# A change to a kernel

A Trainium2 kernel in raw Bass. Each change is traced through the code before it is run; then its result is given, and at the end why.

## The inputs

The reference program's inputs, by name, type and shape:

~~~text
x: float32 [3125, 256]
src: int32 [50000]
dst: int32 [50000]
edge_weight: float32 [50000]
L0_gnn_W_self: float32 [3, 256, 256]
L0_gnn_W_neigh: float32 [3, 256, 256]
L0_gnn_bias: float32 [3, 256]
L0_ffn_Wg: float32 [256, 8]
L0_ffn_bg: float32 [8]
L0_ffn_bias: float32 [8]
L0_ffn_W1: float32 [8, 256, 512]
L0_ffn_b1: float32 [8, 512]
L0_ffn_W2: float32 [8, 512, 256]
L0_ffn_b2: float32 [8, 256]
L1_gnn_W1: float32 [256, 256]
L1_gnn_b1: float32 [256]
L1_gnn_W2: float32 [512, 256]
L1_gnn_b2: float32 [256]
L1_gnn_Wl: float32 [512, 256]
L1_gnn_bl: float32 [256]
L1_gnn_root_idx: int32 [128]
L1_ffn_router_w1: float32 [256, 128]
L1_ffn_router_b1: float32 [128]
L1_ffn_router_w2: float32 [128, 6]
L1_ffn_router_b2: float32 [6]
L1_ffn_expert_w1: float32 [6, 256, 256]
L1_ffn_expert_b1: float32 [6, 256]
L1_ffn_expert_w2: float32 [6, 256, 256]
L1_ffn_expert_b2: float32 [6, 256]
L1_ffn_expert_w3: float32 [6, 256, 256]
L1_ffn_expert_b3: float32 [6, 256]
L2_gnn_W: float32 [256, 256]
L2_gnn_att_src: float32 [1, 4, 64]
L2_gnn_att_dst: float32 [1, 4, 64]
L2_gnn_bias: float32 [256]
L2_ffn_router_w: float32 [32, 256]
L2_ffn_router_b: float32 [32]
L2_ffn_W1: float32 [32, 256, 64]
L2_ffn_b1: float32 [32, 64]
L2_ffn_W2: float32 [32, 64, 256]
L2_ffn_b2: float32 [32, 256]
L3_gnn_theta_w: float32 [256, 256]
L3_gnn_theta_b: float32 [256]
L3_gnn_phi_w: float32 [256, 256]
L3_gnn_phi_b: float32 [256]
L3_ffn_sW1: float32 [256, 256]
L3_ffn_sb1: float32 [256]
L3_ffn_sW2: float32 [256, 128]
L3_ffn_sb2: float32 [128]
L3_ffn_sW3: float32 [128, 256]
L3_ffn_sb3: float32 [256]
L3_ffn_eW1: float32 [4, 256, 128]
L3_ffn_eb1: float32 [4, 128]
L3_ffn_eW2: float32 [4, 128, 64]
L3_ffn_eb2: float32 [4, 64]
L3_ffn_eW3: float32 [4, 64, 256]
L3_ffn_eb3: float32 [4, 256]
L3_ffn_gW: float32 [256, 4]
L3_ffn_gb: float32 [4]
~~~

## The kernel

This version passes the check below. Parts that the changes do not touch are left out, as marked.

~~~python
import concourse.bass as bass
import numpy as np
from concourse import mybir
from contextlib import ExitStack
F32, I32, U32, U16, BF16 = mybir.dt.float32, mybir.dt.int32, mybir.dt.uint32, mybir.dt.uint16, mybir.dt.bfloat16
ALU = mybir.AluOpType
ACT = mybir.ActivationFunctionType
AX = mybir.AxisListType.X
N, E, D = 3125, 50000, 256
NB, BLOCKS = 125, 25
TE = 128
GT = 4
# ... lines 13 to 16 left out
RT = RG * GT
GW = 260
HEADS, HD = 4, 64
YW = GW + HEADS
# ... lines 21 to 30 left out
NO_EDGE = TILES * TE
# ... lines 32 to 40 left out
def clear(nc, signals):
    with nc.Block() as block:
        @block.gpsimd
        def _(pool):
            for s in signals.by_name.values():
# ... lines 46 to 57 stand in the diff
        rows = take(4 * wide).rearrange("p (n c j) -> p n c j", n=4, j=TE)
        nxt_f = cut(take(wide))
        bar = cut(take(wide // 2).bitcast(BF16))
# ... lines 61 to 71 stand in the diff
        coefficients = take(2 * STEP)[0:1].rearrange("p (n i) -> p n i", n=2)
        parts = take(2 * BLOCKS * STEP)[0:1].rearrange("p (n d i) -> p n d i", n=2, i=STEP)
        words = take(BLOCKS)[0:1]
# ... lines 75 to 81 stand in the diff
        chosen = take(4 * VISITS_SHOWN * GT).rearrange("p (c v) -> p c v", c=4)
        DST, SRC, WGT, LAST = range(4)
        def in_rows(eng, tile, dram, shift, signal):
            for c in range(3):
                at = shift + c * 128 * TE
                eng.dma_start(tile[:, c, :], dram[at:at + 128 * TE].rearrange("(p j) -> p j", j=TE)).then_inc(signal, 16)
            at = shift + 3 * 128 * TE
            full = (E - at) // TE
            eng.dma_start(tile[0:full, 3, :], dram[at:at + full * TE].rearrange("(p j) -> p j", j=TE)).then_inc(signal, 16)
            at += full * TE
            eng.dma_start(tile[full:full + 1, 3, 0:E - at], dram[at:E].rearrange("(p j) -> p j", p=1)).then_inc(signal, 16)
        block = ctx.enter_context(nc.Block())
        @block.gpsimd
        def _(pool):
            pool.memset(m.ident[:, :], 0.0).then_inc(S("ident0"), 1)
            pool.wait_ge(S("ident0"), 1)
            pool.affine_select(out=m.ident[:, :], in_=m.ident[:, :], compare_op=ALU.not_equal, fill=1.0, base=0,
                               pattern=[[-1, 128]], channel_multiplier=1).then_inc(S("ident"), 1)
            pool.iota(m.iota[:, :], pattern=[[1, 128]], base=0, channel_multiplier=0,
                      allow_small_or_imprecise_dtypes=True).then_inc(S("iota"), 1)
            pool.iota(m.nodes[:, :], pattern=[[NB, BLOCKS]], base=0, channel_multiplier=1,
                      allow_small_or_imprecise_dtypes=True).then_inc(S("nodes"), 1)
            pool.iota(lanes, pattern=[[128, 4]], base=0, channel_multiplier=1,
# ... lines 105 to 110 stand in the diff
            pool.affine_select(out=sp, in_=sp, compare_op=ALU.not_equal, fill=1.0, base=0,
# ... lines 112 to 117 stand in the diff
            in_rows(sp, src_i, a["src"], 0, S("src_in"))
            in_rows(sp, rows[:, WGT], a["edge_weight"], 0, S("wgt_in"))
            sp.wait_ge(S("src_16"), 2)
            for n in range(2):
                for c, full in enumerate([128, 128, 128, 8]):
                    at = c * 128 * TE
                    sp.dma_start(m.src_rows[n, at:at + full * TE].rearrange("(p j) -> p j", j=TE), src_16[0:full, n, c, :])\
# ... lines 125 to 128 left out
            sp.wait_ge(S("bar"), 2)
            sp.dma_start(m.bars[0:1].rearrange("(p j) -> p j", p=1), bar0[0:1, 0:1]).then_inc(S("bars_out"), 16)
            for c in range(3):
                at = 1 + c * 128 * TE
                sp.dma_start(m.bars[at:at + 128 * TE].rearrange("(p j) -> p j", j=TE), bar[:, c, :]).then_inc(S("bars_out"), 16)
# ... lines 134 to 139 stand in the diff
            nc.vector.memset(nxt_i[:, :, :], N - 1 - NOWHERE).then_inc(S("filled"), 1)
            nc.vector.memset(src_i[:, :, :], N - 1).then_inc(S("filled"), 1)
            nc.vector.memset(rows[:, WGT], 0.0).then_inc(S("filled"), 1)
            nc.vector.memset(empty, LOWEST).then_inc(S("empty"), 1)
# ... lines 144 to 146 left out
            nc.vector.memset(m.ones[:, :], 1.0).then_inc(S("ones"), 1)
            nc.vector.memset(m.eps[:, :], 1e-5).then_inc(S("ones"), 1)
            nc.vector.memset(m.turns[:, :], 1).then_inc(S("glo0"), 1)
            nc.vector.memset(m.fr[:, :], 0).then_inc(S("glo0"), 1)
            nc.vector.memset(one_row[:, :], 1.0).then_inc(S("glo0"), 1)
            for n, factors in enumerate([[1.0 - 4096.0] + [-4096.0 * 2 ** i for i in range(3)] + [4096.0 * 8],
# ... lines 153 to 158 stand in the diff
            nc.vector.tensor_scalar(nxt_f[:, :, :], nxt_i[:, :, :], -1.0, float(N - 1), ALU.mult, ALU.add).then_inc(S("nxt_f"), 1)
            dve.wait_ge(S("src_in"), 80)
            nc.vector.tensor_scalar(rows[:, SRC], src_i[:, :, :], -1.0, float(N - 1), ALU.mult, ALU.add).then_inc(S("src_f"), 1)
            dve.wait_ge(S("src_f"), 1)
# ... lines 163 to 165 left out
            nc.vector.tensor_scalar(src_hi[:, :, :], src_i[:, :, :], 7, None, ALU.arith_shift_right).then_inc(S("src_parts"), 1)
            dve.wait_ge(S("src_parts"), 2)
            nc.vector.tensor_copy(src_16[:, 0], src_lo[:, :, :]).then_inc(S("src_16"), 1)
            nc.vector.tensor_copy(src_16[:, 1], src_hi[:, :, :]).then_inc(S("src_16"), 1)
            dve.wait_ge(S("dst_f"), 1)
            dve.wait_ge(S("nxt_f"), 1)
# ... lines 172 to 193 stand in the diff
            c.link(nc.vector.tensor_tensor_scan(ready[:, :], begun[:, 1:25], begun[:, 1:25], float(STEP), ALU.max, ALU.max))
            c.link(nc.vector.scalar_tensor_tensor(ready[:, :], m.iota[0:1, 0:24], float(STEP), ready[:, :], ALU.mult, ALU.add))
            c.link(nc.vector.tensor_scalar(begun[:, 1:25], ready[:, :], float(STEP), None, ALU.add))
            c.link(nc.vector.tensor_scalar(begun[:, 0:1], need[:, 0:1], float(STEP), None, ALU.max))
# ... lines 198 to 201 left out
            c.link(nc.vector.tensor_scalar(after[:, 0:23], ready[:, 1:24], float(VISITS), 65536.0, ALU.min, ALU.mult))
            c.link(nc.vector.tensor_tensor(begun[:, 0:24], begun[:, 0:24], after[:, :], ALU.add))
            c.link(nc.vector.tensor_copy(turns[:, 0:24, 0], begun[:, 0:24]))
            c.link(nc.vector.tensor_copy(in_turn[:, OPENING], m.iota[0:1, 0:STEP]))
            c.link(nc.vector.tensor_tensor(in_turn[:, 0:24], ready[:, :].unsqueeze(2).to_broadcast([1, 24, STEP]),
# ... lines 207 to 218 stand in the diff
            dve.wait_ge(S("coefficients"), 2 * STEP)
            every = VISITS_MAX + BLOCKS * STEP
            nc.vector.tensor_scalar(over[0:25, 0:every], m.bank[6][0:25, 0:every], ends[0:25, 1:2], None, ALU.is_ge).then_inc(S("over"), 1)
            nc.vector.tensor_scalar(over[0:25, every:NUMBERS], m.bank[6][0:25, every:NUMBERS], ends[0:25, 0:1], None, ALU.is_ge)\
                .then_inc(S("over"), 1)
            dve.wait_ge(S("ended"), 1)
            c = Chain(dve, S("visit_steps"), 0, VISIT_ROWS + 3)
# ... lines 226 to 232 left out
            c.link(nc.vector.tensor_tensor(number[:, 0:every], number[:, 0:every], ended[:, 0:every], ALU.subtract))
            c.link(nc.vector.tensor_scalar(number[:, 0:every], number[:, 0:every], float(GROUPS - 1), None, ALU.min))
            c.link(nc.vector.scalar_tensor_tensor(by_tile(tile_row), of_visits(number), float(GT),
# ... lines 236 to 247 left out
            c = Chain(dve, S("word_steps"), 0, 8)
            c.link(nc.vector.tensor_tensor(late(parts[:, 1]), late(by_turn(number)), early(by_turn(number)), ALU.subtract))
# ... lines 250 to 259 left out
                dve.wait_ge(S("columns"), n + 1)
                nc.vector.tensor_copy(out[:, :], m.bank[bank][:, 0:TILES]).then_inc(S("columns_out"), 1)
            for n, (out, bank) in enumerate([(m.node_v, 1), (m.weight_v, 3)]):
                dve.wait_ge(S("columns_v"), n + 1)
# ... lines 264 to 277 stand in the diff
                    t = nc.tensor.transpose(m.bank[1 + n][:, c * 128:(c + 1) * 128], rows[:, n, c, :], m.ident[:, :])
                t.then_inc(S("columns"), 1)
            pe.wait_ge(S("numbers"), 1)
            nc.tensor.matmul(m.bank[6][0:25, 0:NUMBERS], one_row[:, 0:25], number, start=True, stop=True).then_inc(S("numbers_across"), 1)
            pe.wait_ge(S("over"), 2)
            nc.tensor.matmul(m.bank[7][0:1, 0:NUMBERS], m.ones[0:25, :], over[0:25, :], start=True, stop=True).then_inc(S("ended"), 1)
            pe.wait_ge(S("visit_steps"), VISIT_ROWS)
            nc.tensor.matmul(m.bank[0][:, 0:VISITS_SHOWN * GT], one_row, tile_row, start=True, stop=True).then_inc(S("tiles_across"), 1)
            for n, bank, signal, count in [(DST, 1, "dst_f", 1), (WGT, 3, "wgt_in", 80)]:
                pe.wait_ge(S(signal), count)
# ... lines 288 to 291 left out
                if n == DST:
# ... lines 293 to 295 left out
class Chain:
    def __init__(self, eng, signal, t, steps):
        self.eng, self.counter, self.t, self.steps, self.done = eng, signal, t, steps, 0
    def link(self, ins):
        self.done += 1
        ins.then_inc(self.counter, 1)
        self.eng.wait_ge(self.counter, self.t * self.steps + self.done)
    def end(self):
        assert self.done == self.steps, (self.done, self.steps)
def norm_stats(nc, m, S, dve, t, rows, name="norm"):
    c = Chain(dve, S(name + "_steps"), t, 2)
    dve.sem_inc(S("turn"), 1)
    c.link(nc.vector.bn_stats(m.st[:, :], rows))
    dve.sem_inc(S("turn"), 1)
    c.link(nc.vector.bn_aggr(m.mv[:, :], m.st[:, :]))
    c.end()
def norm_rows(nc, m, S, dve, t, rows, name="norm", to=None, free=()):
# ... lines 313 to 315 left out
    to = m.xn if to is None else to
    nc.vector.tensor_scalar(to[:, :], rows, m.mv[:, 0:1], m.rs[:, :], ALU.subtract, ALU.mult).then_inc(S(name + "_xn"), 1)
def norm_dve(nc, m, S, dve, t, rows, name="norm"):
    norm_stats(nc, m, S, dve, t, rows, name)
    norm_rows(nc, m, S, dve, t, rows, name)
def norm_act(nc, m, S, act, t, name="norm"):
    act.wait_ge(S(name + "_steps"), t * 2 + 2)
    nc.scalar.activation(m.ln[:, :], m.mv[:, 1:2], ACT.Ln, bias=m.eps[:, :]).then_inc(S(name + "_ln"), 1)
    act.wait_ge(S(name + "_ln"), t + 1)
    nc.scalar.activation(m.rs[:, :], m.ln[:, :], ACT.Exp, scale=-0.5).then_inc(S(name + "_rs"), 1)
def turn_pe(nc, m, S, pe, t, name="norm", of=None):
    xn = m.xn if of is None else of
    pe.wait_ge(S(name + "_xn"), t + 1)
    nc.tensor.transpose(m.bank[3][:, 0:NB], xn[:, 0:128], m.ident[0:NB, 0:NB])
    nc.tensor.transpose(m.bank[3][:, NB:2 * NB], xn[:, 128:256], m.ident[0:NB, 0:NB]).then_inc(S(name + "_turned"), 1)
def turn_act(nc, m, S, act, t, name="norm", to=None, primed=0):
    to = m.xt if to is None else to
    act.wait_ge(S(name + "_turned"), t + (1 + primed))
    nc.scalar.copy(to[:, :, :], m.bank[3][:, 0:2 * NB].rearrange("p (k n) -> p k n", k=2)).then_inc(S(name + "_xt"), 1)
def product(nc, out, xt, w, signal):
    k = w.shape[1]
    for j in range(k):
        last = nc.tensor.matmul(out, xt[:, j, :], w[:, j, :], start=(j == 0), stop=(j == k - 1))
    last.then_inc(signal, 1)
def first_store(act, m, S, signals=("stored",)):
    for i, signal in enumerate(signals):
        act.dma_start(m.primer[i:i + 1, 0:1], m.ident[0:1, 0:1]).then_inc(S(signal), 16)
def store_act(nc, m, S, act, t, psum, width, table, signal, per_block=1):
    act.wait_ge(S(signal), t + 1)
    act.wait_ge(S("stored"), t * 16 * per_block + 16)
    nc.scalar.copy(m.stage[:, 0:width], psum).then_inc(S("stage"), 1)
    act.wait_ge(S("stage"), t + 2)
    act.dma_start(table[bass.ds(t * NB, NB), :], m.stage[:, 0:width]).then_inc(S("stored"), 16)
def router_steps(experts, softmax, top):
    return 1 + (5 if softmax else 0) + (9 if top == 2 else 3) + (2 if experts < 8 else 0)
def router_start(nc, m, S, dve, t, logits, bias, experts, softmax, top, logits_read=None):
    c = Chain(dve, S("router_steps"), t, router_steps(experts, softmax, top))
    wide = max(experts, 8)
# ... lines 354 to 358 left out
    if logits_read:
        dve.sem_inc(S(logits_read), 1)
    if softmax:
        dve.sem_inc(S("turn"), 1)
# ... lines 363 to 365 left out
def router_pick(nc, m, S, dve, t, c, experts, softmax, top):
    wide, pick = max(experts, 8), m.lg
# ... lines 368 to 373 left out
    dve.sem_inc(S("turn"), 1)
    c.link(nc.vector.max(m.v8[:, :], pick[:, 0:wide]))
    dve.sem_inc(S("turn"), 1)
# ... lines 377 to 394 left out
    nc.vector.tensor_tensor(m.c[:, 0:experts], m.c1[:, 0:experts], m.c2[:, 0:experts], ALU.add).then_inc(S("weights"), 1)
# ... lines 396 to 400 left out
def router_exp(nc, m, S, act, t, experts):
    act.wait_ge(S("router_steps"), t * router_steps(experts, True, 2) + (2 if experts < 8 else 0) + 3)
    nc.scalar.activation(m.ex[:, 0:experts], m.lg[:, 0:experts], ACT.Exp, bias=m.neg[:, :]).then_inc(S("router_exp"), 1)
def router_exp2(nc, m, S, act, t, experts, softmax):
    act.wait_ge(S("router_steps"), t * router_steps(experts, softmax, 2) + (2 if experts < 8 else 0) + (10 if softmax else 5))
    nc.scalar.activation(m.e2[:, :], m.d12[:, :], ACT.Exp).then_inc(S("router_exp2"), 1)
def router_turned_act(nc, m, S, act, t, experts):
    act.wait_ge(S("weights_turned"), t + 1)
    nc.scalar.copy(m.ct[0:experts, :], m.bank[3][0:experts, 256:256 + NB]).then_inc(S("ct"), 1)
def router_pe(nc, m, S, pe, t, experts):
    pe.wait_ge(S("weights"), t + 1)
    nc.tensor.transpose(m.bank[3][0:experts, 256:256 + NB], m.c[:, 0:experts], m.ident[0:NB, 0:NB])\
        .then_inc(S("weights_turned"), 1)
class Loads:
    def __init__(self, pairs, ahead=False):
        self.pairs, self.count, self.flag = pairs, len(pairs), "loaded_ahead" if ahead else "loaded"
    def one(self, sp, S, n):
        out, in_ = self.pairs[n]
        sp.dma_start(out, in_, allow_slow_non_contiguous=True).then_inc(S(self.flag), 16)
    def __call__(self, sp, S):
        for n in range(self.count):
# ... lines 422 to 480 stand in the diff
        S = Signals(ctx, nc, name)
        row, turned = m.scratch[:, 0:D], m.scratch[:, D:D + 256].rearrange("p (k n) -> p k n", k=2)
        soft = m.scratch[:, 2 * D:3 * D]
        rows_before = m.root_count
# ... lines 485 to 487 left out
        def _(sp):
            loads(sp, S)
            sp.dma_start(m.root_in[:, :], root_idx[0:1].partition_broadcast(128)).then_inc(S("root_in"), 16)
            sp.wait_ge(S("loaded"), 16 * loads.count)
            sp.wait_ge(S("root_in"), 16)
        @block.vector
        def _(dve):
            dve.wait_ge(S("root_in"), 16)
            nc.vector.tensor_scalar(m.root_in[:, :], m.root_in[:, :], N - 1, None, ALU.min).then_inc(S("root_found"), 1)
            dve.wait_ge(S("root_found"), 1)
            nc.vector.tensor_scalar(m.root[:, :], m.root_in[:, :], -1.0, float(N - 1), ALU.mult, ALU.add).then_inc(S("root"), 1)
# ... lines 499 to 503 left out
            else:
                nc.vector.tensor_tensor(out, m.bank[6][0:NB, 0:D], bias, ALU.add).then_inc(S("out"), 1)
# ... lines 506 to 512 left out
        def _(act):
            act.wait_ge(S("turned"), 1)
            nc.scalar.copy(turned, m.bank[3][:, 0:256].rearrange("p (k n) -> p k n", k=2)).then_inc(S("turned_in"), 1)
        @block.tensor
        def _(pe):
            pe.wait_ge(S("soft"), 1)
            nc.tensor.transpose(m.bank[3][:, 0:128], soft[:, 0:128], m.ident[:, :])
            nc.tensor.transpose(m.bank[3][:, 128:256], soft[:, 128:256], m.ident[:, :]).then_inc(S("turned"), 1)
            pe.wait_ge(S("turned_in"), 1)
            pe.wait_ge(S("loaded"), 16 * loads.count)
# ... lines 523 to 526 left out
def loaded(eng, S, loads):
    eng.wait_ge(S(loads.flag), 16 * loads.count)
def table_act(nc, m, S, act, t, table, rows, signal, ahead=0, stored="stored"):
    act.wait_ge(S(signal), t + (1 + ahead))
    act.dma_start(table[bass.ds(t * NB, NB), :], rows).then_inc(S(stored), 16)
def attention_weights(nc, m, logit_table, expert_loads):
    ctx = ExitStack()
    with ctx:
        S = Signals(ctx, nc, "attweights")
        rows, small, turned = Arena(m.rows, RT * GW), Arena(m.sel_flat, 4 * GT * NB), Arena(m.ht_flat, 4 * 4 * NB)
        take = small.take
        wide = GT * TE
# ... lines 539 to 543 left out
        table, rest = take(100), take(100)
# ... lines 545 to 549 left out
        counts, upto, before, total = (take(BLOCKS)[0:NB] for _ in range(4))
# ... lines 551 to 576 left out
        own = heads_at(m.own[0:NB, 0:BLOCKS * 2 * HEADS])
# ... lines 578 to 586 left out
        def _(pool):
            pool.iota(lane_i, pattern=[[0, 1]], base=0, channel_multiplier=1).then_inc(S("lane"), 1)
            pool.wait_ge(S("slots"), 1)
            for h in range(HEADS):
                for d in range(BLOCKS):
                    pool.indirect_dma_start(out=m.firsts, out_offset=bass.IndirectOffsetOnAxis(ap=slot_i[:, h, d:d + 1], axis=0),
                                            in_=own[:, d, 0, h:h + 1], in_offset=None).then_inc(S("scattered"), 16)
        @block.sync
        def _(sp):
            sp.wait_ge(S("table0"), 1)
            sp.dma_start(table[:, 0:96].rearrange("p (t h) -> p t h", h=HEADS),
                         logit_table[0:24 * 128, :].rearrange("(t p) h -> p t h", p=128)).then_inc(S("table"), 16)
            sp.dma_start(table[0:N - 24 * 128, 96:100], logit_table[24 * 128:N, :]).then_inc(S("table"), 16)
# ... lines 600 to 622 left out
        def _(dve):
            nc.vector.memset(table, 0.0).then_inc(S("table0"), 1)
# ... lines 625 to 627 left out
            nc.vector.tensor_scalar(until, m.iota[0:NB, 0:NB], m.nodes[:, 0:1], None, ALU.is_ge).then_inc(S("counted"), 1)
# ... lines 629 to 653 left out
            nc.vector.tensor_scalar(m.ends[:, :], upto, float(NO_EDGE), None, ALU.add).then_inc(S("slots"), 1)
# ... lines 655 to 664 left out
            dve.wait_ge(S("table"), 32)
# ... lines 666 to 831 left out
class Experts:
    def __init__(self, count, layers, out, out_chunks):
        self.count, self.layers, self.out, self.out_chunks = count, layers, out, out_chunks
# ... lines 835 to 876 left out
    def act(self, nc, m, S, act, t, jobs):
        n = len(self.hidden)
        for (e, layer), i in self.hidden.items():
# ... lines 880 to 882 left out
            _, c_out, _, bias = self.layers[layer]
# ... lines 884 to 899 left out
def flow_pass(nc, m, name, table, kind, first, tile, last, weighted=False, sp_loads=(), in_between=None, stores={}, dve_first=None, dve_ready=None,
              primes=(), sums=None, accs=None):
    ctx = ExitStack()
    with ctx:
        S = Signals(ctx, nc, name)
# ... lines 905 to 907 left out
        arrived, before = m.arrived, m.arrived_count
# ... lines 909 to 948 left out
                    pool.sem_inc(S("turn"), 1)
# ... lines 950 to 952 left out
                        pool.sem_inc(S("turn"), 1)
# ... lines 954 to 1151 left out
def sage_pass(nc, m, name, table, next_table, w_table, w_self, bias, degrees, sums, loads=None):
    z = lambda t: sums[:, bass.ds(t * YW, GW)]
    of_y = lambda t: m.y[:, bass.ds(t * YW, D)]
    def close_dve(dve, S, t):
        if degrees:
            c = Chain(dve, S("degree_steps"), t, 5)
            at, count = bass.ds(t, 1), z(t)[:, D:D + 1]
# ... lines 1159 to 1177 left out
        nc.vector.tensor_tensor(of_y(t), m.bank[7][0:NB, 0:D], bias, ALU.add).then_inc(S("done"), 1)
# ... lines 1179 to 1217 left out
def conv_pass(nc, m, a, table, next_table, conv_table, w2, b1, ahead_loads):
    own = Loads([(w2, chunks(a["L1_gnn_W2"][0:D])), (b1, across(a["L1_gnn_b1"]))])
# ... lines 1220 to 1228 left out
        nc.vector.tensor_tensor(m.stage[:, 0:D], m.bank[6][0:NB, 0:D], m.root_out[0:NB], ALU.add).then_inc(S("table_rows"), 1)
    def close_act(act, S, t):
        table_act(nc, m, S, act, t, conv_table, m.h[:, :], "sums", stored="stored_sums")
        turn_act(nc, m, S, act, t, primed=1)
# ... lines 1233 to 1279 left out
    held, take, vec = Memory(), m.weights.take, m.vectors.take
    m.weights.reset()
    m.vectors.reset(keep=keep_vectors)
# ... lines 1283 to 1299 left out
def sage_experts_pass(nc, m, held, table, next_table, norm_table):
    w1, w2, wg, b1, b2, bg, bg2, rb, w_next = held.tiles
    loads = held.late
    experts = Experts(8, [(2, 4, lambda e, k, c: w1[:, e, k, c * 128:(c + 1) * 128], lambda e, c: b1[:, e, c:c + 1])],
                      lambda e, k: w2[e][:, k, :], 4)
    side, table_bank = m.bank[5], m.bank[4][0:NB, 0:D]
    logits, turned_weights = side[0:NB, 0:8], side[0:8, 256:256 + NB]
    of_x = lambda t: m.x[:, bass.ds(t * D, D)]
    def enter_dve(dve, S, t):
        rows = of_x(t)
# ... lines 1310 to 1313 left out
        norm_rows(nc, m, S, dve, t, of_x(t), free=[("norm_turned", t + 1)])
# ... lines 1315 to 1338 left out
        turn_act(nc, m, S, act, 0, primed=1)
# ... lines 1340 to 1440 left out
    held, take, vec = Memory(), m.weights.take, m.vectors.take
    m.weights.reset(keep=keep)
    m.vectors.reset(keep=keep_vectors)
# ... lines 1444 to 1467 left out
def conv_experts_pass(nc, m, held, table, next_table, logit_table):
# ... lines 1469 to 1472 left out
    side, table_bank = m.bank[5], m.bank[4]
    conv_rows, router_hidden, logits = side[0:NB, 0:D], side[:, 256:256 + NB], side[0:NB, 384:390]
    of_x = lambda t: m.x[:, bass.ds(t * D, D)]
# ... lines 1476 to 1481 left out
        rows = of_x(t)
# ... lines 1483 to 1490 left out
        norm_rows(nc, m, S, dve, t, of_x(t), free=[("conv_turned", t + 2)])
# ... lines 1492 to 1544 left out
        turn_act(nc, m, S, act, 0, primed=1)
# ... lines 1546 to 1662 left out
    held, take, vec = Memory(), m.weights.take, m.vectors.take
# ... lines 1664 to 1683 left out
def attention_experts_pass(nc, m, held, table, next_table):
    w1, w2, wr, theta, phi, gat_b, tb, pb, rb, b1, b2 = held.tiles
    m.weights.reset(keep=held.used)
    diff = m.weights.take(2 * D).rearrange("p (k f) -> p k f", k=2)
    heads = lambda ap: ap.rearrange("p (h f) -> p h f", h=HEADS)
    wide = lambda ap: ap.unsqueeze(2).to_broadcast([NB, HEADS, HD])
    hidden_bank, mask_bank = [m.bank[1], m.bank[2]], [m.bank[4], m.bank[5]]
    logits, turned_weights = m.bank[3][0:NB, 384:416], m.bank[3][0:32, 256:256 + NB]
    of_x = lambda t: m.x[:, bass.ds(t * D, D)]
# ... lines 1693 to 1707 left out
        rows, sums = of_x(t), with_ones(m.y[:, bass.ds(t * YW, GW)])
# ... lines 1709 to 1724 left out
        norm_rows(nc, m, S, dve, t, of_x(t), free=[("norm_turned", t + 1)])
# ... lines 1726 to 1743 left out
        rows = of_x(t)
# ... lines 1745 to 1752 left out
        nc.vector.tensor_tensor(of_y(t), m.bank[7][0:NB, D:2 * D], m.h[:, :], ALU.add).then_inc(S("own_kept"), 1)
# ... lines 1754 to 1777 left out
        turn_act(nc, m, S, act, 0, primed=1)
# ... lines 1779 to 1821 left out
    def act_block(act, S, d, beside, close, more):
        def relu(b):
            act.wait_ge(S("hidden_sums"), d * 4 + b + 1)
            for c in range(4):
                ins = nc.scalar.activation(m.ht[:, b, c, :], hidden_bank[b % 2][:, c * NB:(c + 1) * NB], ACT.Relu,
                                           bias=b1[:, 4 * b + c:4 * b + c + 1])
# ... lines 1828 to 1925 left out
def segment_tops(nc, m, table, closing):
    ctx = ExitStack()
    with ctx:
        S = Signals(ctx, nc, "tops")
        closing_loads, last_biases = closing.early, closing.tiles[-2]
        m.weights.reset(keep=closing.used[0])
        take = m.weights.take
# ... lines 1933 to 1938 left out
        stored = [S(f"stored_{k}") for k in range(2)]
# ... lines 1940 to 1960 left out
                pool.sem_inc(S("turn"), 1)
# ... lines 1962 to 2021 left out
        def _(pe):
            pe.sem_inc(S("turned"), 2 * RG)
# ... lines 2024 to 2028 left out
            def turn(i, j):
                k = j % RG
                pe.wait_ge(rows_in[k], i * 128 + (64 * (j // RG) + 64))
                pe.wait_ge(S("scanned"), i * (2 * SWEEP) + (2 * j + 2))
                for h in range(2):
                    for s in range(GT):
                        ins = nc.tensor.transpose(m.bank[2 * (j % 2) + h][:, s * TE:(s + 1) * TE],
                                                  tile(k, s)[:, h * 128:(h + 1) * 128], m.ident[:, :])
                    ins.then_inc(S("turned"), 1)
# ... lines 2038 to 2056 left out
    held, take, vec = Memory(), m.weights.take, m.vectors.take
# ... lines 2058 to 2082 left out
def closing_experts(nc, m, held, out):
    ctx = ExitStack()
    with ctx:
        S = Signals(ctx, nc, "closing")
        take = m.weights.take
        m.weights.reset(keep=held.used[0])
        s1, s2, s3, e1, e2, e3, wg, sb1, sb2, eb1, eb2, b3, gb = held.tiles
        W = 4
        xt = [take(2 * W * NB).rearrange("p (k n) -> p k n", k=2) for _ in range(2)]
# ... lines 2092 to 2097 left out
        st = take(W * 6)[0:NB].rearrange("p (t f) -> p t f", t=W)
        mv = take(W * 2)[0:NB].rearrange("p (t f) -> p t f", t=W)
        small = lambda: take(W)[0:NB]
        ln, rs, top, top2, sums, inverse, first, gap, gap_exp, w1, w2 = (small() for _ in range(11))
# ... lines 2102 to 2104 left out
        xn = [take(W * D)[0:NB].rearrange("p (t f) -> p t f", t=W) for _ in range(2)]
        batches = [(d, min(W, BLOCKS - d)) for d in range(0, BLOCKS, W)]
        gathered = lambda d, n: m.rows[0:NB, d * GW:(d + n) * GW].rearrange("p (t w) -> p t w", w=GW)[:, :, 0:D]
        of_x = lambda d, n: m.x[:, d * D:(d + n) * D].rearrange("p (t f) -> p t f", f=D)
# ... lines 2109 to 2134 left out
        def _(dve):
# ... lines 2136 to 2140 left out
            def entry(b):
# ... lines 2142 to 2160 left out
                ins.then_inc(S("xn"), 1)
            def router(b):
# ... lines 2163 to 2165 left out
                wide = lambda v: v[:, 0:n].unsqueeze(2).to_broadcast([NB, n, 4])
# ... lines 2167 to 2192 left out
                nc.vector.tensor_tensor(cw[:, 0:n, 0:4], cut(part1), cut(part2), ALU.add).then_inc(S("weights"), 1)
# ... lines 2194 to 2215 left out
        def _(act):
            def deviation(b):
                n = batches[b][1]
                act.wait_ge(S("entry_steps"), ENTRY * b + 4)
                nc.scalar.activation(ln[:, 0:n], mv[:, 0:n, 1], ACT.Ln, bias=m.eps[:, :]).then_inc(S("ln"), 1)
                act.wait_ge(S("ln"), b + 1)
                nc.scalar.activation(rs[:, 0:n], ln[:, 0:n], ACT.Exp, scale=-0.5).then_inc(S("rs"), 1)
            def turned(b):
                n = batches[b][1]
                for k in range(2):
                    act.wait_ge(S("turned"), 2 * b + k + 1)
                    nc.scalar.copy(xt[b % 2][:, k, 0:n * NB], m.bank[k][:, 0:n * NB]).then_inc(S("xt"), 1)
            def hidden(b, job):
                w = batches[b][1] * NB
                act.wait_ge(S("hidden_sums"), HIDDEN * b + job + 1)
                if job < 2:
                    to, bias = hs[:, job, 0:w], sb1[:, job:job + 1]
                elif job < 6:
                    to, bias = h1[:, job - 2, 0:w], eb1[:, job - 2:job - 1]
                elif job == 6:
                    to, bias = hs[:, 2, 0:w], sb2
                else:
                    to, bias = h2[:, job - 7, 0:w], eb2[:, job - 7:job - 6]
                nc.scalar.activation(to, bank_of(b, job)[:, 0:w], ACT.Relu, bias=bias).then_inc(S("hidden"), 1)
            deviation(0)
            turned(0)
            for b, (d, n) in enumerate(batches):
                act.wait_ge(S("router_steps"), ROUTER * b + 3)
                nc.scalar.activation(ex[:, 0:n], lg[:, 0:n], ACT.Exp).then_inc(S("gate_exp"), 1)
# ... lines 2245 to 2247 left out
                nc.scalar.activation(gap_exp[:, 0:n], gap[:, 0:n], ACT.Exp).then_inc(S("gap_exp"), 1)
# ... lines 2249 to 2253 left out
                nc.scalar.copy(ct[0:5, 0:n * NB], turned_w[0:5, 0:n * NB]).then_inc(S("ct"), 1)
# ... lines 2255 to 2261 left out
        def _(pe):
# ... lines 2263 to 2271 left out
            def turn(b, k):
                n = batches[b][1]
                if k == 0:
                    pe.wait_ge(S("xn"), b + 1)
                    if b:
                        pe.wait_ge(S("xt"), 2 * b)
                for t in range(n):
                    ins = nc.tensor.transpose(m.bank[k][:, t * NB:(t + 1) * NB], xn[b % 2][:, t, k * 128:(k + 1) * 128],
                                              m.ident[0:NB, 0:NB])
                ins.then_inc(S("turned"), 1)
            def gate(b, t):
                if t == 0:
                    pe.wait_ge(S("xt"), 2 * b + 2)
# ... lines 2285 to 2346 left out
class Arena:
    def __init__(self, tensor, size):
        self.tensor, self.size, self.used = tensor, size, 0
    def reset(self, keep=0):
        self.used = keep
    def take(self, columns):
        at, self.used = self.used, self.used + columns
        assert self.used <= self.size, (self.used, self.size)
        return self.tensor[:, at:at + columns]
def build(nc, a, out):
    m = Memory()
    ctx = ExitStack()
    with ctx:
# ... lines 2360 to 2368 left out
        m.rows = sb("rows", [128, RT * GW])
# ... lines 2370 to 2375 left out
        m.ident = sb("ident", [128, 128])
        m.iota = sb("iota", [128, 128])
        m.ones = sb("ones", [128, 1])
# ... lines 2379 to 2382 left out
        m.xn, m.h, m.h2 = small("xn h h2", [D, D, D])
        m.stage = sb("stage", [NB, GW])
        m.xt, m.xs = sb("xt", [128, 2, NB]), sb("xs", [128, 2, NB])
        m.xn2 = sb("xn2", [NB, D])
# ... lines 2387 to 2389 left out
        m.st, m.mv, m.ln, m.rs, m.eps = small("st mv ln rs eps", [6, 2, 1, 1, 1])
# ... lines 2391 to 2398 left out
        m.own = sb("own", [NB, (BLOCKS + 1) * 2 * HEADS])
        m.ends = sb("ends", [NB, BLOCKS], I32)
# ... lines 2401 to 2409 left out
        m.own_rows = m.scratch[0:NB, 2 * GT * YW + D:2 * GT * YW + D + GW]
# ... lines 2411 to 2414 left out
        m.weights = Arena(m.weights_t, 8 * 2 * 512 + 8 * 4 * D + 2 * D)
# ... lines 2416 to 2420 left out
        m.bank = [ctx.enter_context(nc.psum_tensor(f"bank{i}", [128, 512], F32)) for i in range(8)]
        m.acc = m.bank[0][0:NB, :]
        m.hid = [m.bank[1], m.bank[2]]
        m.src_rows = nc.dram_tensor("src_rows", (2, TILES * TE), U16).ap()
        m.firsts = nc.dram_tensor("first_slots", (4 * 65536 + N * HEADS, 1), F32).ap()
        m.bars = nc.dram_tensor("bars", (1 + TILES * TE,), BF16).ap()
        dram = lambda name, width: nc.dram_tensor(name, (N, width), F32).ap()
        tables = [dram(f"table_{i}", D) for i in range(6)]
        norm_table, conv_table, attention_table, logit_table = (
# ... lines 2430 to 2445 stand in the diff
        sage_pass(nc, m, "sage1", tables[1], tables[2], sage_w[:, 2], sage_w[:, 5], sage_b[:, 2], False, m.y, sage_experts.early)
        sage_experts_pass(nc, m, sage_experts, tables[2], tables[3], norm_table)
        m.weights.reset()
        m.vectors.reset(keep=m.root_vectors)
        w = m.weights.take(2 * D).rearrange("p (k f) -> p k f", k=2)
        root_row(nc, m, "root1", norm_table, a["L1_gnn_root_idx"], w, True, None, m.root_out[0:NB],
                 Loads([(w, chunks(a["L1_gnn_W2"][D:2 * D]))]))
        m.weights.reset()
        m.vectors.reset(keep=m.root_vectors)
# ... lines 2455 to 2457 left out
        conv_pass(nc, m, a, tables[3], tables[4], conv_table, w, b, conv_experts.early)
        m.weights.reset()
        m.vectors.reset(keep=m.root_vectors)
# ... lines 2461 to 2489 left out
~~~

## The check

Each version is built for the chip and then run in the instruction-level simulator with its race detector on. The run must end, and the outputs must be finite and agree with the reference within bounds. A version can fail by a data race, a semaphore race, a deadlock, NaN or inf, wrong values, a read of memory that it has not written, or a refusal by the build. The simulator fills memory that was never written with NaN and refuses most reads of bytes that still belong to an earlier tile. The race detector takes semaphore waits and drains, with what follows from them, as order. Queue order serves between TensorE's matmuls and transposes, except in the row-tile case below; on another engine it does not order a compute instruction's write after an earlier compute instruction's read, whatever the distance. It also counts as data races, when nothing orders them, two engines on one PSUM bank and 32-partition quadrant, reads included; two matmuls from different row tiles of one tiling mode into one bank and quadrant; and two Pool instructions in which different Q7 cores both read or both write the same 16 partitions, the cores being counted from each operand's start partition. A wait on an engine's compute instruction covers its earlier compute instructions. Most reads of SBUF or PSUM bytes last written under another tensor's name are refused, padding included.

## Change 1, to the kernel above

~~~diff
--- before.py
+++ after.py
@@ -46,12 +46,12 @@
                 pool.sem_clear(s)
 def chunks(ap, p=128):
     return ap.rearrange("(k p) m -> p k m", p=p)
-def edge_tables(nc, m, a):
+def edge_tables(nc, m, a, loads, held_columns):
     ctx = ExitStack()
     with ctx:
         S = Signals(ctx, nc, "edges")
         wide = 4 * TE
-        m.weights.reset()
+        m.weights.reset(keep=held_columns)
         take = m.weights.take
         cut = lambda ap: ap.rearrange("p (c j) -> p c j", j=TE)
         dst_i, nxt_i, src_i = (cut(take(wide).bitcast(I32)) for _ in range(3))
@@ -61,11 +61,10 @@
         src_hi, src_lo = (cut(take(wide).bitcast(I32)) for _ in range(2))
         src_16 = take(wide).bitcast(U16).rearrange("p (n c j) -> p n c j", n=2, j=TE)
         empty = take(4 * wide)
-        below = take(wide)
+        FULL = E // (GT * TE)
+        tail_i, tail_f = take(1).bitcast(I32)[0:FULL], take(1)[0:FULL]
+        starts_at, below = (take(24)[0:FULL] for _ in range(2))
         bar0 = take(1).bitcast(BF16)[0:1]
-        cnt = take(24)
-        ptr_i, glo_i = (take(24)[0:1].bitcast(I32) for _ in range(2))
-        glo_f = take(24)[0:1]
         NUMBERS = VISITS_MAX + BLOCKS * STEP + GROUPS
         VISIT_ROWS = 5
         need, begun = (take(BLOCKS)[0:1] for _ in range(2))
@@ -75,7 +74,7 @@
         ready = take(24)[0:1]
         number, ended = (take(NUMBERS)[0:1] for _ in range(2))
         over = take(NUMBERS)
-        ends, ends_i = take(2), take(1).bitcast(I32)
+        ends = take(2)
         one_row, after = take(128)[0:1], take(24)[0:1]
         lanes = take(4)
         tile_row, shift_row = (take(VISITS_SHOWN * GT)[0:1] for _ in range(2))
@@ -105,6 +104,8 @@
                       allow_small_or_imprecise_dtypes=True).then_inc(S("iota"), 1)
             pool.iota(number[:, 0:VISITS_MAX], pattern=[[1, VISITS_MAX]], base=0, channel_multiplier=0,
                       allow_small_or_imprecise_dtypes=True).then_inc(S("iota"), 1)
+            pool.iota(starts_at, pattern=[[NB, 24]], base=NB, channel_multiplier=0,
+                      allow_small_or_imprecise_dtypes=True).then_inc(S("starts_at"), 1)
             pool.memset(m.spread[:, :], 0.0).then_inc(S("spread0"), 1)
             pool.wait_ge(S("spread0"), 1)
             sp = m.spread[:, :].rearrange("e (f h) -> e f h", h=64)
@@ -112,6 +113,8 @@
                                pattern=[[-1, 32], [0, 64]], channel_multiplier=1).then_inc(S("iota"), 1)
         @block.sync
         def _(sp):
+            sp.dma_start(tail_i, a["dst"][0:FULL * GT * TE].rearrange("(g e) -> g e", e=GT * TE)[:, GT * TE - 1:GT * TE],
+                         allow_slow_non_contiguous=True).then_inc(S("tail_in"), 16)
             sp.wait_ge(S("filled"), 4)
             in_rows(sp, dst_i, a["dst"], 0, S("dst_in"))
             in_rows(sp, nxt_i, a["dst"], 1, S("nxt_in"))
@@ -134,6 +137,7 @@
             at = 1 + 3 * 128 * TE
             sp.dma_start(m.bars[at:at + 8 * TE].rearrange("(p j) -> p j", j=TE), bar[0:8, 3, :]).then_inc(S("bars_out"), 16)
             sp.wait_ge(S("bars_out"), 80)
+            loaded(sp, S, loads)
         @block.vector
         def _(dve):
             nc.vector.memset(dst_i[:, :, :], N - 1 - NOWHERE).then_inc(S("filled"), 1)
@@ -153,6 +157,11 @@
                                          [32.0] + [2.0 ** (20 + i) for i in range(4)]]):
                 for i, factor in enumerate(factors):
                     nc.vector.memset(coefficients[:, n, i:i + 1], factor).then_inc(S("coefficients"), 1)
+            dve.wait_ge(S("tail_in"), 16)
+            nc.vector.tensor_scalar(tail_f, tail_i, -1.0, float(N - 1), ALU.mult, ALU.add).then_inc(S("tail_f"), 1)
+            dve.wait_ge(S("tail_f"), 1)
+            dve.wait_ge(S("starts_at"), 1)
+            nc.vector.tensor_scalar(below, starts_at, tail_f, None, ALU.is_gt).then_inc(S("below"), 1)
             dve.wait_ge(S("dst_in"), 80)
             nc.vector.tensor_scalar(rows[:, DST], dst_i[:, :, :], -1.0, float(N - 1), ALU.mult, ALU.add).then_inc(S("dst_f"), 1)
             dve.wait_ge(S("nxt_in"), 80)
@@ -172,22 +181,11 @@
             nc.vector.tensor_tensor(rows[:, LAST], rows[:, DST], nxt_f[:, :, :], ALU.not_equal).then_inc(S("last_f"), 1)
             dve.wait_ge(S("last_f"), 1)
             nc.vector.tensor_scalar(bar[:, :, :], rows[:, LAST], LOWEST, None, ALU.mult).then_inc(S("bar"), 1)
-            for b in range(1, BLOCKS):
-                if b > 1:
-                    dve.wait_ge(S("cnt"), b - 1)
-                nc.vector.tensor_scalar(below[:, :], rows[:, DST].rearrange("p c j -> p (c j)"), float(NB * b), 0.0,
-                                        ALU.is_lt, ALU.add, accum_out=cnt[:, b - 1:b]).then_inc(S("cnt"), 1)
-            dve.wait_ge(S("ptr"), 1)
-            nc.vector.tensor_copy(ptr_i[:, :], m.bank[0][0:1, 0:24]).then_inc(S("ptr_i"), 1)
-            dve.wait_ge(S("ptr_i"), 1)
-            nc.vector.tensor_scalar(glo_i[:, :], ptr_i[:, :], 9, None, ALU.arith_shift_right).then_inc(S("glo_i"), 1)
-            dve.wait_ge(S("glo_i"), 1)
             dve.wait_ge(S("glo0"), 3)
-            nc.vector.tensor_copy(glo_f[:, :], glo_i[:, :]).then_inc(S("glo_f"), 1)
-            dve.wait_ge(S("glo_f"), 1)
             dve.wait_ge(S("iota"), 4)
+            dve.wait_ge(S("groups_done"), 1)
             c = Chain(dve, S("turn_steps"), 0, 15)
-            c.link(nc.vector.tensor_copy(need[:, 0:24], glo_f[:, :]))
+            c.link(nc.vector.tensor_copy(need[:, 0:24], m.bank[0][0:1, 0:24]))
             c.link(nc.vector.memset(need[:, 24:25], float(GROUPS - 1)))
             c.link(nc.vector.tensor_tensor(need[:, :], need[:, :], m.iota[0:1, 1:BLOCKS + 1], ALU.add))
             c.link(nc.vector.scalar_tensor_tensor(begun[:, 1:25], m.iota[0:1, 0:24], -float(STEP), need[:, 1:25], ALU.mult, ALU.add))
@@ -207,12 +205,10 @@
                                            m.iota[0:1, 0:STEP].unsqueeze(1).to_broadcast([1, 24, STEP]), ALU.add))
             c.end()
             nc.vector.tensor_copy(number[:, NUMBERS - GROUPS:NUMBERS], m.iota[0:1, 0:GROUPS]).then_inc(S("numbers"), 1)
-            c = Chain(dve, S("end_steps"), 0, 5)
+            c = Chain(dve, S("end_steps"), 0, 3)
             dve.wait_ge(S("ends_across"), 1)
-            c.link(nc.vector.tensor_copy(ends_i[0:24, :], m.bank[5][0:24, 0:1]))
-            c.link(nc.vector.tensor_scalar(ends_i[0:24, :], ends_i[0:24, :], 9, None, ALU.arith_shift_right))
             c.link(nc.vector.memset(ends[:, 0:1], float(GROUPS - 1)))
-            c.link(nc.vector.tensor_copy(ends[0:24, 0:1], ends_i[0:24, :]))
+            c.link(nc.vector.tensor_copy(ends[0:24, 0:1], m.bank[5][0:24, 0:1]))
             c.link(nc.vector.scalar_tensor_tensor(ends[0:25, 1:2], m.nodes[0:25, 0:1], 1.0, ends[0:25, 0:1], ALU.add, ALU.add))
             c.end()
             dve.wait_ge(S("numbers_across"), 1)
@@ -264,14 +260,15 @@
                 nc.vector.tensor_copy(out[:, :], m.bank[bank][:, 0:VISITS_SHOWN * GT]).then_inc(S("columns_out"), 1)
         @block.scalar
         def _(act):
+            loads(act, S)
             act.preload_act_table_set("natural_log_exp_and_others")
         @block.tensor
         def _(pe):
             pe.wait_ge(S("ident"), 1)
             pe.wait_ge(S("ones"), 2)
-            pe.wait_ge(S("cnt"), 24)
-            nc.tensor.matmul(m.bank[0][0:1, 0:24], m.ones[:, :], cnt[:, :], start=True, stop=True).then_inc(S("ptr"), 1)
-            nc.tensor.matmul(m.bank[5][0:24, 0:1], cnt[:, :], m.ones[:, :], start=True, stop=True).then_inc(S("ends_across"), 1)
+            pe.wait_ge(S("below"), 1)
+            nc.tensor.matmul(m.bank[0][0:1, 0:24], m.ones[0:FULL, :], below, start=True, stop=True).then_inc(S("groups_done"), 1)
+            nc.tensor.matmul(m.bank[5][0:24, 0:1], below, m.ones[0:FULL, :], start=True, stop=True).then_inc(S("ends_across"), 1)
             for n, signal, count in [(SRC, "src_f", 1), (LAST, "last_f", 1)]:
                 pe.wait_ge(S(signal), count)
                 for c in range(4):
@@ -422,59 +419,100 @@
             self.one(sp, S, n)
 def across(ap, p=NB):
     return ap.partition_broadcast(p)
-def first_block(nc, m, table, w_table, w_self, bias, loads):
+def first_block(nc, m, table, w_table, w_self, bias):
     ctx = ExitStack()
     with ctx:
         S = Signals(ctx, nc, "first")
+        take = m.weights.take
+        per_block = lambda width: take(BLOCKS * width)[0:NB].rearrange("p (t f) -> p t f", t=BLOCKS)
+        st, mv, ln, rs = per_block(6), per_block(2), per_block(1), per_block(1)
+        xn, xt, stage = [m.xn, m.xn2], [m.xt, m.xs], [m.stage, m.h]
+        turned_bank = [m.bank[2], m.bank[3]]
+        table_bank, own_bank = ([m.bank[n][0:NB, 0:D] for n in pair] for pair in ((4, 6), (5, 7)))
+        of_x = lambda t: m.x[:, t * D:(t + 1) * D]
         block = ctx.enter_context(nc.Block())
         @block.sync
         def _(sp):
-            loads(sp, S)
-            sp.wait_ge(S("loaded"), 16 * loads.count)
-            sp.sem_inc(S("weights_in"), 1)
-            sp.wait_ge(S("stored"), 16 * BLOCKS + 16)
+            sp.wait_ge(S("stored"), 16 * BLOCKS)
         @block.vector
         def _(dve):
-            dve.wait_ge(S("weights_in"), 1)
-            norm_dve(nc, m, S, dve, 0, m.x[:, 0:D])
-            with dve.Fori(0, BLOCKS - 1) as t:
-                dve.wait_ge(S("norm_turned"), t + 1)
-                norm_dve(nc, m, S, dve, t + 1, m.x[:, bass.ds((t + 1) * D, D)])
-                own_part_dve(nc, m, S, dve, t, bias)
-            own_part_dve(nc, m, S, dve, BLOCKS - 1, bias)
+            def statistics(t):
+                nc.vector.bn_stats(st[:, t], of_x(t)).then_inc(S("statistics"), 1)
+                dve.wait_ge(S("statistics"), t + 1)
+                nc.vector.bn_aggr(mv[:, t], st[:, t]).then_inc(S("aggregated"), 1)
+            def rows(t):
+                dve.wait_ge(S("rs"), t + 1)
+                if t >= 2:
+                    dve.wait_ge(S("turned"), t - 1)
+                nc.vector.tensor_scalar(xn[t % 2][:, :], of_x(t), mv[:, t, 0:1], rs[:, t], ALU.subtract, ALU.mult).then_inc(S("xn"), 1)
+            def own(t):
+                dve.wait_ge(S("own_rows"), t + 1)
+                nc.vector.tensor_tensor(m.y[:, t * YW:t * YW + D], own_bank[t % 2], bias, ALU.add).then_inc(S("own_kept"), 1)
+            for t in range(3):
+                statistics(t)
+            for t in range(BLOCKS):
+                rows(t)
+                if t + 3 < BLOCKS:
+                    statistics(t + 3)
+                if t >= 2:
+                    own(t - 2)
+            own(BLOCKS - 2)
+            own(BLOCKS - 1)
         @block.scalar
         def _(act):
-            first_store(act, m, S)
-            norm_act(nc, m, S, act, 0)
-            turn_act(nc, m, S, act, 0)
-            with act.Fori(0, BLOCKS - 1) as t:
-                norm_act(nc, m, S, act, t + 1)
-                store_act(nc, m, S, act, t, m.bank[6][0:NB, 0:D], D, table, "table_rows")
-                act.wait_ge(S("own_rows"), t + 2)
-                turn_act(nc, m, S, act, t + 1)
-            store_act(nc, m, S, act, BLOCKS - 1, m.bank[6][0:NB, 0:D], D, table, "table_rows")
+            def deviation(t):
+                act.wait_ge(S("aggregated"), t + 1)
+                nc.scalar.activation(ln[:, t], mv[:, t, 1:2], ACT.Ln, bias=m.eps[:, :]).then_inc(S("ln"), 1)
+                act.wait_ge(S("ln"), t + 1)
+                nc.scalar.activation(rs[:, t], ln[:, t], ACT.Exp, scale=-0.5).then_inc(S("rs"), 1)
+            def turned(t):
+                act.wait_ge(S("turned"), t + 1)
+                if t >= 2:
+                    act.wait_ge(S("own_rows"), t - 1)
+                nc.scalar.copy(xt[t % 2][:, :, :], turned_bank[t % 2][:, 0:2 * NB].rearrange("p (k n) -> p k n", k=2)).then_inc(S("xt"), 1)
+            def store(t):
+                act.wait_ge(S("table_rows"), t + 1)
+                if t >= 2:
+                    act.wait_ge(S("stored"), 16 * (t - 1))
+                nc.scalar.copy(stage[t % 2][:, 0:D], table_bank[t % 2]).then_inc(S("staged"), 1)
+                act.wait_ge(S("staged"), t + 1)
+                act.dma_start(table[t * NB:(t + 1) * NB, :], stage[t % 2][:, 0:D]).then_inc(S("stored"), 16)
+            for t in range(2):
+                deviation(t)
+            for t in range(BLOCKS):
+                turned(t)
+                if t + 2 < BLOCKS:
+                    deviation(t + 2)
+                if t:
+                    store(t - 1)
+            store(BLOCKS - 1)
         @block.tensor
         def _(pe):
-            for name in ("stage", "done", "own_rows"):
-                pe.sem_inc(S(name), 1)
-            pe.wait_ge(S("weights_in"), 1)
-            turn_pe(nc, m, S, pe, 0)
-            with pe.Fori(0, BLOCKS - 1) as t:
-                pe.wait_ge(S("done"), t + 1)
-                table_and_own_pe(nc, m, S, pe, t, w_table, w_self)
-                pe.wait_ge(S("norm_xt"), t + 1)
-                turn_pe(nc, m, S, pe, t + 1)
-            pe.wait_ge(S("done"), BLOCKS)
-            table_and_own_pe(nc, m, S, pe, BLOCKS - 1, w_table, w_self)
+            def turn(t):
+                pe.wait_ge(S("xn"), t + 1)
+                if t >= 2:
+                    pe.wait_ge(S("xt"), t - 1)
+                for k in range(2):
+                    ins = nc.tensor.transpose(turned_bank[t % 2][:, k * NB:(k + 1) * NB], xn[t % 2][:, k * 128:(k + 1) * 128],
+                                              m.ident[0:NB, 0:NB])
+                ins.then_inc(S("turned"), 1)
+            def products(t):
+                pe.wait_ge(S("xt"), t + 1)
+                if t >= 2:
+                    pe.wait_ge(S("staged"), t - 1)
+                    pe.wait_ge(S("own_kept"), t - 1)
+                product(nc, table_bank[t % 2], xt[t % 2], w_table, S("table_rows"))
+                product(nc, own_bank[t % 2], xt[t % 2], w_self, S("own_rows"))
+            turn(0)
+            for t in range(BLOCKS):
+                if t + 1 < BLOCKS:
+                    turn(t + 1)
+                products(t)
     clear(nc, S)
 def table_and_own_pe(nc, m, S, pe, t, w_table, w_self):
     pe.wait_ge(S("norm_xt"), t + 1)
     product(nc, m.bank[6][0:NB, 0:D], m.xt, w_table, S("table_rows"))
     product(nc, m.bank[7][0:NB, 0:D], m.xt, w_self, S("own_rows"))
-def own_part_dve(nc, m, S, dve, t, bias):
-    dve.wait_ge(S("own_rows"), t + 2)
-    dve.wait_ge(S("stage"), t + 2)
-    nc.vector.tensor_tensor(m.y[:, bass.ds(t * YW, D)], m.bank[7][0:NB, 0:D], bias, ALU.add).then_inc(S("done"), 1)
 def root_row(nc, m, name, table, root_idx, w, leaky, bias, out, loads):
     ctx = ExitStack()
     with ctx:
@@ -2430,16 +2468,19 @@
             dram("norm_table", D), dram("conv_table", D), dram("attention_table", GW), dram("logit_table", HEADS))
         m.primer = dram("primer", 1)
         m.scanned = nc.dram_tensor("scanned", (TILES * TE + 1, D), F32).ap()
-        edge_tables(nc, m, a)
         m.weights.reset()
         m.vectors.reset()
         sage_w = m.weights.take(6 * 2 * D).rearrange("p (i k f) -> p i k f", i=6, k=2)
         sage_b = m.vectors.take(3 * D)[0:NB].rearrange("p (i f) -> p i f", i=3)
-        loads = Loads([(m.x[:, :].rearrange("p (t f) -> p t f", f=D), a["x"].rearrange("(t p) f -> p t f", p=NB))] +
+        loads = Loads([(m.x[:, t * D:(t + 5) * D].rearrange("p (t f) -> p t f", f=D), a["x"][t * NB:(t + 5) * NB].rearrange("(t p) f -> p t f", p=NB))
+                       for t in range(0, BLOCKS, 5)] +
                       [(sage_w[:, i], chunks(a["L0_gnn_W_neigh"][i])) for i in range(3)] +
                       [(sage_w[:, 3 + i], chunks(a["L0_gnn_W_self"][i])) for i in range(3)] +
                       [(sage_b[:, i], across(a["L0_gnn_bias"][i])) for i in range(3)])
-        first_block(nc, m, tables[0], sage_w[:, 0], sage_w[:, 3], sage_b[:, 0], loads)
+        edge_tables(nc, m, a, loads, 6 * 2 * D)
+        m.weights.reset(keep=6 * 2 * D)
+        first_block(nc, m, tables[0], sage_w[:, 0], sage_w[:, 3], sage_b[:, 0])
+        m.weights.reset(keep=6 * 2 * D)
         sage_pass(nc, m, "sage0", tables[0], tables[1], sage_w[:, 1], sage_w[:, 4], sage_b[:, 1], True,
                   m.weights.take(BLOCKS * YW)[0:NB])
         sage_experts = sage_expert_weights(m, a, 6 * 2 * D, 3 * D)
~~~

### Trace

1. The diff in order.
 - `edge_tables` gains `loads, held_columns` and resets `m.weights` with `keep=held_columns`.
 - `below` shrinks, `cnt`, `ptr_i`, `glo_i`, `glo_f` and `ends_i` go, and `tail_i`, `tail_f`, `starts_at` come.
 - Pool gets an iota on `starts_at`. Sync gets a DMA on `tail_in` and a final `loaded`. Scalar issues `loads`.
 - Vector computes `tail_f` and `below` in place of 24 accumulating counts. `end_steps` goes from 5 to 3. `need` and `ends` read banks 0 and 5 directly.
 - PE contracts over 97 partitions and signals `groups_done`.
 - `first_block` is unrolled, with pairs for `xn`, `xt`, stage, and banks 2/3, 4/6 and 5/7.
 - `build` makes the loads earlier, with `m.x` in five pieces.

2. Space in `m.weights`: the limit is 8192 + 8192 + 512 = 16896 columns. Held: 3072. The three int tiles, `rows`, `nxt_f` and `bar` add 1536 + 2048 + 512 + 256, giving 7424. `src_hi`/`src_lo`, `src_16` and `empty` add 3584, giving 11008. `tail_i`, `tail_f`, `starts_at`, `below` and `bar0` add 51, giving 11059. `need`/`begun` 50, coefficients 10, parts 250, words 25 and `ready` 24 (STEP is 5 by the factor lists) give 11418. `number`, `ended` and `over` each have at most 512 columns, since `NUMBERS` fits a bank: 12954. `ends`, `one_row`, `after` and `lanes` give 13112. `tile_row`/`shift_row` are at most 1024 and `chosen` at most 2048: 16184. In bytes that is 64736 of 67584, so it fits.

3. Is the new group number the old one? `FULL` = 50000 // 512 = 97. The old value was the count of edges with reversed dst below 125·b, shifted right by 9. For sorted edges the full groups lying wholly below the boundary are exactly those whose last element is below it, and `starts_at > tail_f` tests that with `starts_at` = 125, 250, ..., 3000. The last group is partial and adds nothing to a floor of at most 97. The sums are small whole numbers in fp32. The values agree.

4. Shapes and writers. `tail_i` [97,1] comes from column 511 of a [97,512] view, ending at 49664 ≤ 50000. `tail_f` is a [97,1] scalar. Vector waits `tail_in` 16, `tail_f` 1 and `starts_at` 1 before it reads. The matmuls are [97,1]ᵀ·[97,24] into bank 0 and [97,24]ᵀ·[97,1] into bank 5, after `ones` 2 and `below` 1. Every operand is written over all the partitions read.

5. Do the removed waits leave a hole? PE no longer waits `cnt` 24, so it runs ahead. Its transposes wait `src_f` and `last_f` themselves, into banks 2 and 4. Vector reads bank 0 after `groups_done`, while PE may write bank 5, a different bank. The later bank 0 matmul waits `visit_steps`, which Vector reaches after copying `need`. Bank 5 is read after `ends_across`. `end_steps` links memset, copy and scalar_tensor_tensor: 3, as declared. Vector waits `groups_done`, which needs only `below`, `ident` and `ones`, all earlier. No cycle.

6. The early loads: 5 + 3 + 3 + 3 = 14 DMAs on `loaded`. Their weight destination is columns 0 to 3071, which `edge_tables` keeps. The only wait is for all 224, `loaded(sp, S, loads)`, so no partial count matters. Some lines of `edge_tables` are left out; nothing printed there touches `m.x` or `m.vectors`.

7. `first_block`, Vector. `statistics(t)` takes `statistics` to t+1 before `bn_aggr`, and each t has its own columns. `rows(0)` waits `rs` 1. `rows(2)` waits `turned` 1 before it overwrites `xn[0]`, read by `turn(0)`. `rows(24)` waits `turned` 23, which is `turn(22)`. Correct.

8. PE and the banks. `turn(2)` waits `xt` 1, the scalar copy out of bank 2 at t=0. `products(2)` waits `staged` 1 and `own_kept` 1 before banks 4 and 5 are rewritten. Trip 12 waits 11 for each, trip 24 waits 23. Scalar `turned(2)` waits `own_rows` 1, after both products that read `xt[0]`. Bank reads and writes are ordered.

9. Can the pipeline lock? PE runs turn 0, turn 1, products 0, turn 2, products 1, turn 3, products 2. Turn 2 needs `xn` 3, from `rows(2)`, which needs `rs` 3 from `deviation(2)`, issued after `turned(0)`. Products 2 needs `staged` 1 from `store(0)`, issued at scalar trip 1, and `own_kept` 1 from `own(0)` at vector trip 2, which needs only `own_rows` 1. All can progress; the end issues own(23), own(24) and store(24).

10. The stores. Is `stored` exact when `stage[t % 2]` is reused? The lines are `if t >= 2: act.wait_ge(S("stored"), 16 * (t - 1))`, then the copy, then `act.dma_start(...).then_inc(S("stored"), 16)`.
 - store(0): no `stored` wait, DMA 0 reads `m.stage`.
 - store(1): no `stored` wait, DMA 1 reads `m.h`. DMA 0 may still be in flight.
 - store(2): waits `stored` ≥ 16, with DMA 0 and DMA 1 both able to add, 32 in all. It then overwrites `m.stage`, which DMA 0 reads.
 - store(12): waits 176; DMA 10 and DMA 11 may both be outstanding.
 - store(24): waits 368, with DMA 22 and DMA 23 possible.

11. Does the scalar queue order the two DMAs' increments? The Trainium skill's page "DMA: Bandwidth & Descriptors" says completion is not FIFO per issuing engine, and that when two DMAs in flight share a semaphore the later one's increments can fill the earlier one's count; it asks for one semaphore per in-flight slot. By its HWDGE account the sequencer posts 16 − k at once. With 125 partitions outermost k would be 5, so 11 of DMA 1's increments can arrive before its data moves. The value 16 can then be 5 from DMA 0's side short of completion.

12. Does another wait close it? Between store(1) and store(2) Scalar waits `turned`, `own_rows`, `aggregated`, `ln`, `table_rows` and `staged`. None follows a store DMA. Sync's `sp.wait_ge(S("stored"), 16 * BLOCKS)` is the full 400 and holds back nobody before the end. The replaced `store_act` waited `t * 16 * per_block + 16`, every increment issued so far, primer included, so one DMA was in flight. `segment_tops` keeps `stored_0` and `stored_1` apart for two in flight. The suspicion stands.

13. Ranking. The edge changes, the early loads, the space and the new bank pipeline close. The one fault is the wait at store(2), on a count that increments of DMA 0 or DMA 1 can meet. The same ambiguity leaves the `m.stage` overwrite unordered against DMA 0's read, a data race as consequence, but the ambiguous wait is met first. The forecast is a semaphore race on `stored` in `first_block`.

Verdict before the run: it fails with a semaphore race (chance of passing: 8 in 100).

### Result

The version failed with a semaphore race.

~~~text
SemaphoreRace: Activation (I-639) waits for semaphore $175 first_stored >= 16, which can be met by Activation (I-618) (incremented it to 16) and also by Activation (I-629) (incremented it to 32): on hardware the wait may pass after either.
~~~

## Trying a fix

Steps 10 to 12 found it: I-639 is the wait for 16 on `first_stored` in `store(2)`; I-618 is the DMA of `store(0)`, counted to 16, and I-629 that of `store(1)`, counted to 32. A repair is to give each of the two staging tiles a store count of its own.

~~~diff
--- before.py
+++ after.py
@@ -434,5 +434,6 @@
         @block.sync
         def _(sp):
-            sp.wait_ge(S("stored"), 16 * BLOCKS)
+            sp.wait_ge(S("stored_0"), 16 * ((BLOCKS + 1) // 2))
+            sp.wait_ge(S("stored_1"), 16 * (BLOCKS // 2))
         @block.vector
         def _(dve):
@@ -474,8 +475,8 @@
                 act.wait_ge(S("table_rows"), t + 1)
                 if t >= 2:
-                    act.wait_ge(S("stored"), 16 * (t - 1))
+                    act.wait_ge(S(f"stored_{t % 2}"), 16 * (t // 2))
                 nc.scalar.copy(stage[t % 2][:, 0:D], table_bank[t % 2]).then_inc(S("staged"), 1)
                 act.wait_ge(S("staged"), t + 1)
-                act.dma_start(table[t * NB:(t + 1) * NB, :], stage[t % 2][:, 0:D]).then_inc(S("stored"), 16)
+                act.dma_start(table[t * NB:(t + 1) * NB, :], stage[t % 2][:, 0:D]).then_inc(S(f"stored_{t % 2}"), 16)
             for t in range(2):
                 deviation(t)
~~~

Before `store(t)` the semaphore of its parity has t // 2 DMAs issued, and the wait asks for all of them, so no other increment can meet it and the tile's last read is ordered. The final totals are 13 and 12 stores, 208 and 192. One more semaphore is taken, and `clear` covers it through `by_name`. The remaining risk is a second fault hidden behind the first, in the early loads, left-out lines or later passes; steps 7 to 9 hold on recount. Chance of passing: 88 in 100.

The patched version passed the check.

The run confirms that the race on `stored` is gone and that no second fault shows in the simulator; the patched version was not run on a chip. The patch cures the fault. Two stores may still be in flight, one per stage tile, so no overlap and no part of the change is given up; the cost is one more semaphore. The two hunks ran together, so neither is proven alone. No further place to mend shows in the printed lines.

## Why change 1 failed

The deciding rule stands in the Trainium skill's page "DMA: Bandwidth & Descriptors": completion is not FIFO per issuing engine, and increments of a later DMA in flight can fill the count of an earlier one on a shared semaphore. Among increments of DMAs in flight, as here, one that a wait does not count is safe only when it is ordered after the wait, or after the increments that the wait counted. DMA 1 is issued before the wait in `store(2)` and is not ordered after DMA 0's completion, so its increments are neither. Before the change `store_act` did ask for all of it, the primer included, which held it to one store in flight.

A chip could be harmed (not run). By the skill's HWDGE account, 125 partitions give k = 5, so each DMA posts 11 at once. Two make 22, so the wait for 16 can pass before any data has moved. The scalar copy may then overwrite `m.stage` while DMA 0 still reads it, and wrong rows reach the table.

The trace in hindsight. Steps 10 and 11 decided it, and both hold. Step 12 rightly ruled out another closing wait and named what protected the old kernel. The sums of step 2 (16184 columns, 64736 bytes), the 14 loads and 224 of step 6, and the 176 and 368 of step 10 recount correctly. The pass of the patched version settles, for the simulator, the doubts on space, the new group count, early loads and the bank pipeline. Step 6 rested partly on left-out lines of `edge_tables`, as it said.

To carry over. When a store is changed from one staging buffer to two, compare each reuse wait with the sum of all increments already issued on that semaphore; if it is smaller, look at each DMA that it leaves out. Unless that DMA is ordered after the completion of those counted, its increments can meet the wait. A semaphore for each buffer repairs this and keeps two stores in flight; a wait for every increment issued is also exact, but it leaves no earlier store in flight when it passes.
